# A change to a kernel

A Trainium2 kernel in raw Bass. Each change is traced through the code before it is run; then its result is given, and at the end why.

## The inputs

From the reference program:

~~~python
kernel_name = 'mk_conv_preact_d2_conv_nchw256_0340c3'
~~~

The reference program's inputs, by name, type and shape:

~~~text
x: float32 [8, 256, 128, 128]
L0_conv_w1: float32 [64, 256]
L0_conv_b1: float32 [64]
L0_conv_wd: float32 [64, 1, 3, 3]
L0_conv_bd: float32 [64]
L0_conv_w2: float32 [144, 64]
L0_conv_b2: float32 [144]
L1_conv_Wq: float32 [256, 256]
L1_conv_bq: float32 [256]
L1_conv_Wk: float32 [256, 256]
L1_conv_bk: float32 [256]
L1_conv_Wv: float32 [256, 256]
L1_conv_bv: float32 [256]
~~~

## The kernel

This version passes the check below. Parts that the changes do not touch are left out, as marked.

~~~python
from contextlib import ExitStack
import concourse.bass as bass
from concourse import mybir
F32 = mybir.dt.float32
BF16 = mybir.dt.bfloat16
FP16 = mybir.dt.float16
I32 = mybir.dt.int32
ALU = mybir.AluOpType
ACT = mybir.ActivationFunctionType
P = 128
IMAGES, CH, ROWS, COLS = 8, 256, 128, 128
HALVES = CH // P
PIX = ROWS * COLS
TAPS = 9
KW = 3
GROUPS = 16
GC = CH // GROUPS
CR = 64
NW = TAPS * GROUPS
BR = 4
NB = ROWS // BR
TAIL = 3
LOADS = ((NB - TAIL + 1) // 2, (NB - TAIL) // 2)
BP = BR * COLS
PADW = COLS + 2
RING = 8
ROWT = KW * CH
FILLS = BR * HALVES // 4
PAIRS = ROWS // 2
HEADS = 8
GN_EPS = 1e-5
KSUM_EPS = 1e-6
EXPONENT = 0x7F800000
TINY = 1e-30
W_RANGE = 512.0
BIAS_ROWS = 96
PARTS = 3
DEN_COLS = 32
def two_block_kernel(nc, x, w1t, b1, wd, bd, w2t, b2, wk, bk, wqv_in, bq, bv, ident_in, gmean_in, headmask_in, densel_in, partsel_in, headsel_in, out):
    x_v = x.rearrange("b (h p) r c -> b p h (r c)", p=P)
    out_v = out.rearrange("b (h p) r c -> b p h (r c)", p=P)
    with ExitStack() as ctx:
        def sb(name, shape, dt=F32):
            return ctx.enter_context(nc.sbuf_tensor(name, shape, dt))
        def sem(name):
            return ctx.enter_context(nc.semaphore(name))
        X = sb("X", [P, HALVES, PIX])
        w1_s = sb("w1_s", [P, HALVES, P])
        b1_s = sb("b1_s", [P, 1])
        wd_s = sb("wd_s", [P, TAPS])
        wdiag = sb("wdiag", [P, TAPS, P])
        zero_row = sb("zero_row", [P, PADW])
        bd_s = sb("bd_s", [P, 1])
        w2_s = sb("w2_s", [P, NW])
        wk_parts = sb("wk_parts", [P, 2, HALVES, CH], FP16)
        k_unscale = sb("k_unscale", [P, 2])
        bv_row = sb("bv_row", [1, CH])
        ident = sb("ident", [P, P])
        gmean = sb("gmean", [P, P])
        headmask = sb("headmask", [P, P])
        densel = sb("densel", [P, HALVES, DEN_COLS])
        partsel = sb("partsel", [P, 2])
        ones_bf = sb("ones_bf", [BIAS_ROWS, P], BF16)
        b2_parts = sb("b2_parts", [BIAS_ROWS, NW], BF16)
        k_parts = sb("k_parts", [BIAS_ROWS, CH], BF16)
        bq_s = sb("bq_s", [P, HALVES])
# ... lines 67 to 69 left out
        gn_mean = sb("gn_mean", [P, 2])
        gn_avg = sb("gn_avg", [P, 2])
        gn_dev = sb("gn_dev", [P, 2])
        gn_var = sb("gn_var", [P, 2])
        gn_ln = sb("gn_ln", [P, 2])
        gn_r0 = sb("gn_r0", [P, 2])
        gn_t = sb("gn_t", [P, 2])
        gn_rstd = sb("gn_rstd", [P, 2])
        gn_shift = sb("gn_shift", [P, 2])
        gn_neg = sb("gn_neg", [P, 2])
        xn = sb("xn", [P, 2, HALVES, BR, PADW])
        w_last = sb("w_last", [P, 2, GROUPS])
        y = sb("y", [P, 2, BR, PADW])
        y_last = sb("y_last", [CR, COLS])
        y2 = sb("y2", [P, 2, 2, COLS])
        place = sb("place", [P, 2 * KW * CH])
        sums = place[:, :].rearrange("p (s k c) -> p s k c", s=2, k=KW)
        wqv = place[:, 0:HALVES * 2 * CH].rearrange("p (h m) -> p h m", h=HALVES)
        arena = sb("arena", [P, RING * ROWT + 2 * TAPS * CH])
        xt = arena[:, 0:RING * ROWT]
        ring = xt.rearrange("p (r k c) -> p r k c", r=RING, k=KW)
        prod = arena[:, RING * ROWT:].rearrange("p (s k c) -> p s k c", s=2, k=TAPS)
        at = [0]
        def piece(n):
            at[0] += n
            return arena[:, at[0] - n:at[0]]
# ... lines 96 to 98 left out
        XO = CH + 1
# ... lines 100 to 106 left out
        ksum_row = piece(CH)[0:1, :]
        b2_row = piece(NW)[0:1, :]
        part_rest = piece(CH)[0:1, :]
        part_mid = piece(CH)[0:1, :].bitcast(BF16)[:, 0:CH]
# ... lines 111 to 132 left out
        ps = ctx.enter_context(nc.psum_tensor("ps", [P, 8, 512], F32))
        XT_BANK, W_BANK, INV_BANK = 0, 4, 6
        Y_BANK, Y2_BANK = 3, 3
        KZ_BANK, KT_BANK, KX_BANK = 0, 2, 4
        QZ_BANK, NUM_BANK, DEN_BANK, WIDE_BANK = 0, 4, 6, (7, 6)
        GN_BANK, SHIFT_BANK = 2, 6
        FOLD_BANK = 6
        const_loaded = sem("const_loaded")
# ... lines 141 to 153 left out
        y_halo = sem("y_halo")
        y_evac = sem("y_evac")
        y2_mm = sem("y2_mm")
        y2_evac = sem("y2_evac")
        xt_mm = sem("xt_mm")
        xt_evac = sem("xt_evac")
        ring_clear = sem("ring_clear")
        w_ready = sem("w_ready")
# ... lines 162 to 164 left out
        mult_done = sem("mult_done")
# ... lines 166 to 169 left out
        x1_done = sem("x1_done")
# ... lines 171 to 196 left out
        N_CONST = 15
        block = ctx.enter_context(nc.Block())
        def images(eng, image):
            with eng.Fori(0, IMAGES - 1) as i:
                image(i, False)
            image(IMAGES - 1, True)
        def block_steps(eng, step):
            for s in range(-2, 2):
                step(s, s % 2)
            with eng.Fori(1, NB // 2 - 2) as j:
                step(2 * j, 0)
                step(2 * j + 1, 1)
            for s in range(NB - 4, NB):
                step(s, s % 2)
        def ahead(s, n):
            return not isinstance(s, int) or 0 <= s + n < NB
        def first(s, n):
            return isinstance(s, int) and s < n
        @block.sync
        def _(sp):
# ... lines 217 to 222 left out
            def load(i, t, par):
                sp.dma_start(X[:, :, bass.ds(t * BP, BP)], x_v[i, :, :, bass.ds(t * BP, BP)]).then_inc(x_loaded[par], 16)
# ... lines 225 to 235 left out
            def image(i, last):
                def store(t, par):
                    sp.wait_ge(out_ready, NB * i + t + 1)
                    sp.dma_start(out_v[i, :, :, bass.ds(t * BP, BP)], X[:, :, bass.ds(t * BP, BP)]).then_inc(out_stored[par], 16)
                def next_load(t_half, par):
                    if not last:
                        sp.wait_ge(out_stored[par], 16 * (NB // 2 * i + t_half + 1))
                        sp.wait_ge(x_loaded[par], 16 * (LOADS[par] * (i + 1) + t_half))
                        load(i + 1, 2 * t_half + par, par)
                sp.wait_ge(x1_done, PAIRS * (i + 1))
                sp.dma_start(wqv, wqv_in.rearrange("(h p) n -> p h n", p=P)).then_inc(w_loaded, 16)
                sp.wait_ge(gn_ready, 2 * i + 2)
# ... lines 248 to 260 left out
                def place_tail(t):
                    if not last:
                        sp.wait_ge(out_stored[t % 2], 16 * (NB // 2 * i + t // 2 + 1))
                        sp.dma_start(X[:, :, t * BP:(t + 1) * BP], tail[:, t - (NB - TAIL), :, :]).then_inc(x_placed, 16)
# ... lines 265 to 275 left out
        def _(pool):
            def image(i, last):
                def add_products(s, par, r):
                    row = BR * s + r
                    pool.wait_ge(mult_two, ROWS * i + row + 1)
                    if not (first(s, 1) and r < 2):
                        pool.wait_ge(inv_ready, ROWS * i + row - 1)
                    nc.gpsimd.tensor_tensor(sums[:, r % 2, :, :], prod[:, r % 2, 0:KW, :], prod[:, r % 2, KW:2 * KW, :],
                                            ALU.add).then_inc(sum_two, 1)
                    pool.wait_ge(w_last_ready, ROWS * i + row + 1)
                    if not (first(s, 1) and r < 2):
                        pool.wait_ge(last_used, ROWS * i + row - 1)
                    if r % 2 == 1 and not (isinstance(s, int) and s == NB - 1 and r == BR - 1):
                        pool.wait_ge(xt_evac, FILLS * (NB * i + s) + r // 2 + 2)
                    if first(s, 1) and r == 0:
                        pool.wait_ge(xt_evac, FILLS * NB * i + 1)
                    slot = (BR * par + r + 1) % RING
                    nc.gpsimd.tensor_tensor(
                        prod[:, r % 2, TAPS - 1, :].rearrange("p (g c) -> p g c", c=GC),
                        w_last[:, r % 2, :].unsqueeze(2).to_broadcast([P, GROUPS, GC]),
                        ring[:, slot, KW - 1, :].rearrange("p (g c) -> p g c", c=GC), ALU.mult).then_inc(last_made, 1)
                    pool.wait_ge(mult_done, ROWS * i + row + 1)
                    pool.wait_ge(sum_two, ROWS * i + row + 1)
                    nc.gpsimd.tensor_tensor(sums[:, r % 2, 0, :], sums[:, r % 2, 0, :], prod[:, r % 2, 2 * KW, :],
                                            ALU.add).then_inc(sum_done, 1)
                def add_block(s, par):
                    for r in range(BR):
                        add_products(s, par, r)
# ... lines 304 to 310 left out
                def add_output(t):
                    xa = X[:, :, bass.ds(t * BP, BP)]
                    pool.wait_ge(num_read, NB * i + t + 1)
                    nc.gpsimd.tensor_tensor(xa, ratio[:, :, :], xa, ALU.add).then_inc(out_ready, 1)
                def q_sum(t, par):
                    for h in range(HALVES):
                        pool.wait_ge(q_relu_ready, 2 * (NB * i + t) + h + 1)
                        pool.wait_ge(ql_ready, 2 * (NB * i + t) + h + 1)
                        nc.gpsimd.tensor_tensor(q_sb[:, par, h, :], q_sb[:, par, h, :], q_act[:, par, h, :],
                                                ALU.add).then_inc(q_ready, 1)
# ... lines 321 to 331 left out
        def _(act):
            def gn_guess(n):
                act.wait_ge(gn_in, 3 * n + 3)
                nc.scalar.activation(gn_ln[:, :], gn_var[:, :], ACT.Ln)
                act.drain()
                nc.scalar.activation(gn_r0[:, :], gn_ln[:, :], ACT.Exp, scale=-0.5).then_inc(gn_root, 1)
            def normalise(i, b, par):
                if not first(b, 2):
                    act.wait_ge(xt_mm, FILLS * (NB * i + b - 1))
                for h in range(HALVES):
                    ins = nc.scalar.activation(
                        xn[:, par, h, :, 1:1 + COLS],
                        X[:, h, bass.ds(b * BP, BP)].rearrange("p (r c) -> p r c", r=BR),
                        ACT.Identity, bias=gn_shift[:, h:h + 1], scale=gn_rstd[:, h:h + 1])
                ins.then_inc(xn_ready, 1)
            def y_out(i, b, par):
                act.wait_ge(y_mm, NB * i + b + 1)
                yp = ps[:, Y_BANK, :].rearrange("p (r c) -> p r c", r=BR)
                def put(lo, dst, src):
                    return nc.scalar.activation(dst, src, ACT.Identity, bias=b1_s[lo:lo + CR, :])
                if first(b, 1):
                    nc.scalar.copy(y[0:CR, par, 0, :], zero_row[0:CR, :])
                else:
                    put(CR, y[CR:P, 1 - par, BR - 1:BR, 1:1 + COLS], yp[CR:P, 0:1, :]).then_inc(y_halo, 1)
                    nc.scalar.copy(y[0:CR, par, 0, 1:1 + COLS], y_last[:, :])
                put(0, y[0:CR, par, 1:BR, 1:1 + COLS], yp[0:CR, 0:BR - 1, :])
                put(CR, y[CR:P, par, 0:BR - 1, 1:1 + COLS], yp[CR:P, 1:BR, :])
                if not (isinstance(b, int) and b == 0):
                    act.drain()
                put(0, y_last[:, :], yp[0:CR, BR - 1, :]).then_inc(y_evac, 1)
                if isinstance(b, int) and b == NB - 1:
                    nc.scalar.copy(y[CR:P, par, BR - 1, :], zero_row[CR:P, :]).then_inc(y_halo, 1)
            def y2_out(i, b, par):
                act.wait_ge(y2_mm, NB * i + b + 1)
                nc.scalar.activation(y2[:, par, :, :], ps[:, Y2_BANK, 0:2 * COLS].rearrange("p (r c) -> p r c", r=2),
                                     ACT.Identity, bias=bd_s[:, :]).then_inc(y2_evac, 1)
            def xt_out(i, b, par):
                for f in range(FILLS):
                    if not first(b, 2):
                        act.wait_ge(mult_done, ROWS * i + BR * b - 5 + 2 * f)
                    if first(b, 1) and f == 0:
                        act.wait_ge(ring_clear, i + 1)
                    act.wait_ge(xt_mm, FILLS * (NB * i + b) + f + 1)
                    r = par * BR + 2 * f
                    nc.scalar.copy(ring[:, r:r + 2, :, :].rearrange("p r k c -> p (r k c)"),
                                   ps[:, XT_BANK:XT_BANK + 3, :].rearrange("p b n -> p (b n)")).then_inc(xt_evac, 1)
            def softplus_log(dst, z, scale=1.0, bias=0.0, z_read=None):
                ins = nc.scalar.activation(dst, z, ACT.Abs, scale=scale, bias=bias)
                if z_read is not None:
                    ins.then_inc(z_read, 1)
                act.drain()
                nc.scalar.activation(dst, dst, ACT.Exp, scale=-1.0)
                act.drain()
                return nc.scalar.activation(dst, dst, ACT.Ln, bias=1.0)
            nc.scalar.preload_act_table_set("natural_log_exp_and_others")
            act.wait_ge(init_done, 1)
            gn_guess(0)
            def image(i, last):
                act.wait_ge(gn_ready, 2 * i + 1)
                normalise(i, 0, 0)
                normalise(i, 1, 1)
                def step(s, par):
                    if isinstance(s, int) and s == 1:
                        act.wait_ge(x_placed, 16 * TAIL * (i + 1))
                    starts = isinstance(s, int) and s < 0
                    if ahead(s, 2):
                        y_out(i, s + 2, par)
                    if isinstance(s, int) and s == -2:
                        xt_out(i, 0, 0)
                    if ahead(s, 1):
                        if not starts:
                            xt_out(i, s + 1, 1 - par)
                        y2_out(i, s + 1, 1 - par)
                    if ahead(s, 3) and not (isinstance(s, int) and s == -2):
                        normalise(i, s + 3, 1 - par)
                block_steps(act, step)
                gn_guess(2 * i + 1)
                def k_pair(u, par):
                    act.wait_ge(kz_mm, PAIRS * i + u + 1)
                    if not first(u, 2):
                        act.wait_ge(k_ready, PAIRS * i + u - 1)
                    softplus_log(k_act[:, par, :], ps[:, KZ_BANK + par, :], k_unscale[:, 1:2]).then_inc(kl_ready, 1)
                    act.wait_ge(kt_mm, PAIRS * i + u + 1)
                    if not first(u, 2):
                        act.wait_ge(kx_done, PAIRS * i + u - 1)
                    nc.scalar.copy(xt_sb[:, par, :, 0:CH], ps[:, KT_BANK + par, :].rearrange("p (t m) -> p t m", t=2)
                                   ).then_inc(kt_evac, 1)
                k_pair(0, 0)
                k_pair(1, 1)
                with act.Fori(1, PAIRS // 2) as j:
                    k_pair(2 * j, 0)
                    k_pair(2 * j + 1, 1)
                def q_log(t, par):
                    for h in range(HALVES):
                        act.wait_ge(qz_mm, 2 * (NB * i + t) + h + 1)
                        softplus_log(q_act[:, par, h, :], ps[:, QZ_BANK + 2 * par + h, :],
                                     bias=q_bias[:, h:h + 1], z_read=qz_read).then_inc(ql_ready, 1)
                def wide_out(t):
                    for h in range(HALVES):
                        act.wait_ge(wide_mm, 2 * (NB * i + t) + h + 1)
                        if h == 0 and not first(t, 1):
                            act.wait_ge(num_read, NB * i + t)
                        nc.scalar.copy(rden_wide[:, h, :], ps[:, WIDE_BANK[h], :]).then_inc(wide_evac, 1)
                act.wait_ge(bias_ready, i + 1)
                q_log(0, 0)
                if not last:
                    act.wait_ge(fold_in, 3 * i + 3)
                    for k in range(TAIL):
                        t = NB - TAIL + k
                        act.dma_start(tail[:, k, :, :], x_v[i + 1, :, :, t * BP:(t + 1) * BP]).then_inc(tail_loaded, 16)
                q_log(1, 1)
                wide_out(0)
# ... lines 444 to 453 left out
        def _(dve):
            def stat(t):
                for h in range(HALVES):
                    nc.vector.bn_stats(stats[:, h, bass.ds(t, 1), :], X[:, h, bass.ds(t * BP, BP)])
            def stat_loaded(n, t, t_half, par):
                dve.wait_ge(x_loaded[par], 16 * (LOADS[par] * n + t_half + 1))
                stat(t)
            def groupnorm_start():
                dve.drain()
                for h in range(HALVES):
                    ins = nc.vector.bn_aggr(mean_var[:, h, :], stats[:, h, :, :].rearrange("p t s -> p (t s)"))
                ins.then_inc(gn_in, 1)
            def groupnorm_end(n, meanwhile=None):
                dve.wait_ge(gn_mm, 2 * n + 1)
                means = ps[:, GN_BANK, 0:4].rearrange("p (h s) -> p h s", h=2)
# ... lines 469 to 472 left out
                dve.drain()
                nc.vector.tensor_tensor(gn_dev[:, :], gn_dev[:, :], gn_dev[:, :], ALU.mult).then_inc(gn_in, 1)
                dve.wait_ge(gn_mm, 2 * n + 2)
                nc.vector.scalar_tensor_tensor(gn_var[:, :], ps[:, GN_BANK, 4:6], GN_EPS, gn_avg[:, :],
                                               ALU.add, ALU.add).then_inc(gn_in, 1)
                if meanwhile is not None:
                    meanwhile()
                dve.wait_ge(gn_root, n + 1)
                nc.vector.tensor_tensor(gn_t[:, :], gn_r0[:, :], gn_r0[:, :], ALU.mult)
                dve.drain()
                nc.vector.tensor_tensor(gn_t[:, :], gn_t[:, :], gn_var[:, :], ALU.mult)
                dve.drain()
                nc.vector.tensor_scalar(gn_t[:, :], gn_t[:, :], -0.5, 1.5, ALU.mult, ALU.add)
                dve.drain()
                nc.vector.tensor_tensor(gn_rstd[:, :], gn_r0[:, :], gn_t[:, :], ALU.mult)
                dve.drain()
                nc.vector.tensor_scalar(gn_neg[:, :], gn_mean[:, :], -1.0, None, ALU.mult)
                nc.vector.scalar_tensor_tensor(gn_shift[:, :], gn_mean[:, :], -1.0, gn_rstd[:, :],
                                               ALU.mult, ALU.mult).then_inc(gn_ready, 1)
            def in_parts(parts, row, n):
                dve.drain()
                nc.vector.tensor_copy(parts[0:1, 0:n], row)
                dve.drain()
                nc.vector.tensor_tensor(part_rest[:, 0:n], row, parts[0:1, 0:n], ALU.subtract)
                dve.drain()
                nc.vector.tensor_copy(part_mid[:, 0:n], part_rest[:, 0:n])
                dve.drain()
                nc.vector.tensor_copy(parts[32:33, 0:n], part_mid[:, 0:n])
                nc.vector.tensor_tensor(part_rest[:, 0:n], part_rest[:, 0:n], part_mid[:, 0:n], ALU.subtract)
                dve.drain()
                return nc.vector.tensor_copy(parts[64:65, 0:n], part_rest[:, 0:n])
            nc.vector.memset(y[:, :, :, :], 0.0)
            nc.vector.memset(b2_parts[:, :], 0.0)
            nc.vector.memset(k_parts[:, :], 0.0)
            nc.vector.memset(one_row, 1.0)
            nc.vector.memset(ones_bf[:, :], 1.0)
            nc.vector.memset(zero_row[:, :], 0.0)
            nc.vector.memset(xn[:, :, :, :, 0:1], 0.0)
            nc.vector.memset(xn[:, :, :, :, PADW - 1:PADW], 0.0)
            dve.wait_ge(const_loaded, 16 * N_CONST)
            for k in range(TAPS):
                nc.vector.tensor_scalar(wdiag[:, k, :], ident[:, :], wd_s[:, k:k + 1], None, ALU.mult)
            in_parts(b2_parts, b2_row[:, :], NW).then_inc(init_done, 1)
            nc.vector.tensor_reduce(w_max[:, :], wk_raw.rearrange("p h m -> p (h m)"), mybir.AxisListType.X, ALU.max,
                                    apply_absolute_value=True).then_inc(w_max_in, 1)
            dve.wait_ge(w_max_mm, 1)
            nc.vector.tensor_reduce(w_pow[:, 0:1], ps[0:1, GN_BANK, 0:P], mybir.AxisListType.X, ALU.max)
            dve.drain()
            nc.vector.tensor_scalar(w_pow[:, 0:1], w_pow[:, 0:1], TINY, None, ALU.max)
            dve.drain()
            nc.vector.tensor_scalar(w_pow[:, 0:1].bitcast(I32), w_pow[:, 0:1].bitcast(I32), EXPONENT, None, ALU.bitwise_and)
            dve.drain()
            nc.vector.tensor_scalar(w_pow[:, 1:2], w_pow[:, 0:1], 1.0 / W_RANGE, None, ALU.mult)
            dve.drain()
            nc.vector.reciprocal(w_pow[:, 0:1], w_pow[:, 1:2]).then_inc(w_max_in, 1)
            dve.wait_ge(w_max_mm, 2)
            nc.vector.tensor_copy(k_unscale[:, :], ps[:, GN_BANK, 0:2])
            dve.drain()
            nc.vector.tensor_scalar(wk_raw, wk_raw, k_unscale[:, 0:1], None, ALU.mult)
            nc.vector.tensor_scalar(bk_row, bk_row, k_unscale[0:1, 0:1], None, ALU.mult)
            dve.drain()
            nc.vector.tensor_copy(wk_parts[:, 0, :, :], wk_raw)
# ... lines 535 to 546 left out
            def image(i, last):
                def products(s, par, r):
                    row = BR * s + r
                    dve.wait_ge(w_ready, ROWS * i + row + 1)
                    if not (first(s, 1) and r < 2):
                        dve.wait_ge(sum_done, ROWS * i + row - 1)
                    nc.vector.tensor_copy(w_last[:, r % 2, :], ps[:, W_BANK + r % 2, NW - GROUPS:NW]).then_inc(w_last_ready, 1)
                    def multiply(lo, hi, slot):
                        kws = min(hi - lo, KW)
                        places = ring[:, slot:slot + (hi - lo + KW - 1) // KW, 0:kws, :]
                        return nc.vector.tensor_tensor(
                            prod[:, r % 2, lo:hi, :].rearrange("p k (g c) -> p (k g) c", c=GC),
                            ps[:, W_BANK + r % 2, GROUPS * lo:GROUPS * hi].unsqueeze(2).to_broadcast(
                                [P, GROUPS * (hi - lo), GC]),
                            places.rearrange("p r k (g c) -> p (r k g) c", c=GC), ALU.mult)
                    if first(s, 1) and r == 0:
                        dve.wait_ge(xt_evac, FILLS * NB * i + 1)
                    above = (BR * par + r - 1) % RING
                    if above == RING - 1:
                        multiply(0, KW, above)
                        multiply(KW, 2 * KW, 0).then_inc(mult_two, 1)
                    else:
                        multiply(0, 2 * KW, above).then_inc(mult_two, 1)
                    if r % 2 == 1 and not (isinstance(s, int) and s == NB - 1 and r == BR - 1):
                        dve.wait_ge(xt_evac, FILLS * (NB * i + s) + r // 2 + 2)
                    if not (first(s, 1) and r < 2):
                        dve.wait_ge(last_used, ROWS * i + row - 1)
                    multiply(2 * KW, TAPS - 1, (BR * par + r + 1) % RING).then_inc(mult_done, 1)
                def add_rows(s, pair):
                    q = 2 * s + pair
                    dve.wait_ge(inv_ready, ROWS * i + 2 * q + 2)
                    xa = X[:, :, bass.ds(q * 2 * COLS, 2 * COLS)]
                    nc.vector.tensor_tensor(xa, ps[:, INV_BANK + pair, :].rearrange("p (h n) -> p h n", h=2), xa,
                                            ALU.add).then_inc(x1_done, 1)
                def step(s, par):
                    if not ahead(s, 0):
                        return
                    products(s, par, 0)
                    products(s, par, 1)
                    if not first(s, 1):
                        add_rows(s - 1, 1)
                    products(s, par, 2)
                    if not first(s, 1):
                        dve.wait_ge(x1_done, PAIRS * i + 2 * s)
                        stat(s - 1)
                    if isinstance(s, int) and s == NB - 1:
                        nc.vector.memset(xt[:, 0:ROWT], 0.0)
                        dve.drain()
                    products(s, par, 3)
                    add_rows(s, 0)
                nc.vector.memset(ring[:, RING - 1, :, :], 0.0).then_inc(ring_clear, 1)
                dve.drain()
                dve.wait_ge(x_placed, 16 * TAIL * (i + 1))
                block_steps(dve, step)
                add_rows(NB - 1, 1)
                dve.drain()
                stat(NB - 1)
                groupnorm_start()
                groupnorm_end(2 * i + 1)
                nc.vector.memset(xt_sb[:, :, :, CH:XO], 1.0)
                def split_x(u, par):
                    if not first(u, 2):
                        dve.wait_ge(kt_mm, PAIRS * i + u - 1)
                    for h in range(HALVES):
                        nc.vector.tensor_scalar(xs[:, par, h, :], X[:, h, bass.ds(u * 2 * COLS, 2 * COLS)],
                                                gn_rstd[:, h:h + 1], gn_shift[:, h:h + 1], ALU.mult, ALU.add)
                    dve.drain()
                    nc.vector.tensor_copy(x_parts[:, par, 0, :, :], xs[:, par, :, :])
                    dve.drain()
                    nc.vector.tensor_tensor(x_parts[:, par, 1, :, :], xs[:, par, :, :], x_parts[:, par, 0, :, :],
                                            ALU.subtract).then_inc(xs_ready, 1)
                def k_sum(u, par):
                    dve.wait_ge(kl_ready, PAIRS * i + u + 1)
                    if not first(u, 2):
                        dve.wait_ge(kx_done, PAIRS * i + u - 1)
                    k = k_sb[:, par, :, :].rearrange("p t m -> p (t m)")
                    nc.vector.tensor_scalar(k, ps[:, KZ_BANK + par, :], k_unscale[:, 1:2], 0.0, ALU.mult, ALU.max)
                    dve.drain()
                    nc.vector.tensor_tensor(k, k, k_act[:, par, :], ALU.add).then_inc(k_ready, 1)
# ... lines 626 to 640 left out
                k_sum(PAIRS - 1, 1)
                dve.wait_ge(kx_done, PAIRS * (i + 1))
                for h in range(HALVES):
                    ins = nc.vector.tensor_copy(kx_sb[:, h, :], ps[:, KX_BANK + h, 0:XO])
# ... lines 645 to 657 left out
                def q_relu(t, par):
                    for h in range(HALVES):
                        dve.wait_ge(qz_read, 2 * (NB * i + t) + h + 1)
                        nc.vector.tensor_scalar(q_sb[:, par, h, :], ps[:, QZ_BANK + 2 * par + h, :], q_bias[:, h:h + 1], 0.0,
                                                ALU.add, ALU.max).then_inc(q_relu_ready, 1)
                def reciprocals(t):
                    dve.wait_ge(den_mm, NB * i + t + 1)
                    nc.vector.reciprocal(rden, ps[:, DEN_BANK, 0:P])
                    dve.drain()
                    nc.vector.tensor_copy(rden_high, rden)
                    dve.drain()
                    nc.vector.scalar_tensor_tensor(rden_rest, rden_high, partsel[:, 0:1], rden, ALU.mult, ALU.add)
                    dve.drain()
                    nc.vector.tensor_copy(rden_high, rden_rest)
                    dve.drain()
                    nc.vector.scalar_tensor_tensor(rden_parts, rden_high, partsel[:, 1:2], rden_rest,
                                                   ALU.mult, ALU.add).then_inc(rden_ready, 1)
                def output(t):
                    dve.wait_ge(num_mm, NB * i + t + 1)
                    dve.wait_ge(wide_evac, 2 * (NB * i + t + 1))
                    if not first(t, 1):
                        dve.wait_ge(out_ready, NB * i + t)
                    nc.vector.tensor_tensor(ratio[:, :, :], ps[:, NUM_BANK:NUM_BANK + 2, :], rden_wide[:, :, :],
                                            ALU.mult).then_inc(num_read, 1)
                LAG = 4
                q_relu(0, 0)
# ... lines 684 to 717 left out
        def _(pe):
            mm = nc.tensor.matmul
            def groupnorm(n):
                pe.wait_ge(gn_in, 3 * n + 1)
                mm(ps[:, GN_BANK, 0:4], gmean[:, :], mean_var[:, :, :].rearrange("p h s -> p (h s)"),
                   start=True, stop=True).then_inc(gn_mm, 1)
                pe.wait_ge(gn_in, 3 * n + 2)
                mm(ps[:, GN_BANK, 4:6], gmean[:, :], gn_dev[:, :], start=True, stop=True).then_inc(gn_mm, 1)
            pe.wait_ge(init_done, 1)
            pe.wait_ge(w_max_in, 1)
            mm(ps[0:1, GN_BANK, 0:P], w_max[:, :], ident[:, :], start=True, stop=True).then_inc(w_max_mm, 1)
            pe.wait_ge(w_max_in, 2)
            mm(ps[:, GN_BANK, 0:2], one_row, w_pow[:, :], start=True, stop=True).then_inc(w_max_mm, 1)
            groupnorm(0)
            def image(i, last):
                def y_of(b, par):
                    pe.wait_ge(xn_ready, NB * i + b + 1)
                    if not first(b, 1):
                        pe.wait_ge(y_evac, NB * i + b)
                    if not first(b, 2):
                        pe.wait_ge(y2_evac, NB * i + b - 1)
                    for h in range(HALVES):
                        ins = mm(ps[:, Y_BANK, :].rearrange("p (r c) -> p r c", r=BR), w1_s[:, h, :],
                                 xn[:, par, h, :, 1:1 + COLS], start=(h == 0), stop=(h == HALVES - 1))
                    ins.then_inc(y_mm, 1)
                def fill(b, par, f):
                    if not (first(b, 1) and f == 0):
                        pe.wait_ge(xt_evac, FILLS * (NB * i + b) + f)
                    for c in range(2 * KW * HALVES):
                        r, kw, h = 2 * f + c // (KW * HALVES), c // HALVES % KW, c % HALVES
                        ins = mm(ps[:, XT_BANK + c // 4, c % 4 * P:(c % 4 + 1) * P], xn[:, par, h, r, kw:kw + COLS], ident[:, :],
                                 start=True, stop=True, is_transpose=True)
                    ins.then_inc(xt_mm, 1)
                def depthwise(b, par):
                    pe.wait_ge(y_halo, NB * i + b + 1)
                    pe.wait_ge(y_evac, NB * (i + 1) if isinstance(b, int) and b == NB - 1 else NB * i + b + 2)
                    if not first(b, 1):
                        pe.wait_ge(y2_evac, NB * i + b)
                    for k in range(TAPS):
                        kh, kw = divmod(k, KW)
                        ins = mm(ps[:, Y2_BANK, 0:2 * COLS].rearrange("p (r c) -> p r c", r=2), wdiag[:, k, :],
                                 y[:, par, kh:kh + 2, kw:kw + COLS], start=(k == 0), stop=(k == TAPS - 1))
                    ins.then_inc(y2_mm, 1)
                def weights(s, par, r):
                    row = BR * s + r
                    if r == 0:
                        pe.wait_ge(y2_evac, NB * i + s + 1)
                    if not (first(s, 1) and r < 2):
                        pe.wait_ge(mult_done, ROWS * i + row - 1)
                    lo = CR * (r // 2)
                    mm(ps[:, W_BANK + r % 2, 0:NW], ones_bf[:, 0:P], b2_parts[:, :], start=True, stop=False)
                    mm(ps[:, W_BANK + r % 2, 0:NW], y2[lo:lo + CR, par, r % 2, :], w2_s[lo:lo + CR, :],
                       start=False, stop=True).then_inc(w_ready, 1)
                def gather_last(s, par, r):
                    pe.wait_ge(last_made, ROWS * i + BR * s + r + 1)
                    if not first(s, 1) and r % 2 == 0:
                        pe.wait_ge(x1_done, PAIRS * i + 2 * s + r // 2 - 1)
                    pe.wait_ge(mult_done, ROWS * i + BR * s + r + 1)
                    for h in range(HALVES):
                        o = h * 256 + (r % 2) * P
                        for k in (TAPS - 2, TAPS - 1):
                            ins = mm(ps[:, INV_BANK + r // 2, o:o + P], prod[:, r % 2, k, h * P:(h + 1) * P], ident[:, :],
                                     start=(r % 2 == 0 and h == 0 and k == TAPS - 2), stop=False, is_transpose=True)
                    ins.then_inc(last_used, 1)
                def gather(s, par, r):
                    pe.wait_ge(sum_done, ROWS * i + BR * s + r + 1)
                    for h in range(HALVES):
                        o = h * 256 + (r % 2) * P
                        for k in range(KW):
                            ins = mm(ps[:, INV_BANK + r // 2, o:o + P], sums[:, r % 2, k, h * P:(h + 1) * P], ident[:, :],
                                     start=False, stop=(r % 2 == 1 and h == 1 and k == KW - 1), is_transpose=True)
                    ins.then_inc(inv_ready, 1)
                def step(s, par):
                    now, before, nxt, nxt2 = ahead(s, 0), ahead(s, -1), ahead(s, 1), ahead(s, 2)
                    if not now:
                        y_of(s + 2, par)
                        if s == -2:
                            for f in range(FILLS):
                                fill(0, 0, f)
                        else:
                            depthwise(0, 0)
                        return
                    weights(s, par, 0)
                    if before:
                        gather_last(s - 1, 1 - par, 2)
                        gather(s - 1, 1 - par, 2)
                    if nxt2:
                        y_of(s + 2, par)
                    weights(s, par, 1)
                    if nxt:
                        fill(s + 1, 1 - par, 0)
                    if before:
                        gather_last(s - 1, 1 - par, 3)
                        gather(s - 1, 1 - par, 3)
                    weights(s, par, 2)
                    if nxt:
                        fill(s + 1, 1 - par, 1)
                    gather_last(s, par, 0)
                    gather(s, par, 0)
                    weights(s, par, 3)
                    if nxt:
                        depthwise(s + 1, 1 - par)
                    gather_last(s, par, 1)
                    gather(s, par, 1)
                block_steps(pe, step)
                for r in (2, 3):
                    gather_last(NB - 1, 1, r)
                    gather(NB - 1, 1, r)
                groupnorm(2 * i + 1)
                def k_of(u, par):
                    pe.wait_ge(xs_ready, PAIRS * i + u + 1)
                    if not first(u, 2):
                        pe.wait_ge(k_ready, PAIRS * i + u - 1)
                    for t in range(2):
                        z = ps[:, KZ_BANK + par, t * CH:(t + 1) * CH]
                        mm(z, ones_bf[:, 0:P], k_parts[:, :], start=True, stop=False)
                        for h in range(HALVES):
                            for xp, wp in ((0, 0), (0, 1), (1, 0)):
                                ins = mm(z, x_parts[:, par, xp, h, t * P:(t + 1) * P], wk_parts[:, wp, h, :],
                                         start=False, stop=(h == 1 and xp == 1))
                    ins.then_inc(kz_mm, 1)
                    if not first(u, 2):
                        pe.wait_ge(kt_evac, PAIRS * i + u - 1)
                    for t in range(2):
                        for h in range(HALVES):
                            o = t * CH + h * P
                            ins = mm(ps[:, KT_BANK + par, o:o + P], xs[:, par, h, t * P:(t + 1) * P], ident[:, :],
                                     start=True, stop=True, is_transpose=True)
                    ins.then_inc(kt_mm, 1)
                def kx_add(u, par):
                    pe.wait_ge(k_ready, PAIRS * i + u + 1)
                    pe.wait_ge(kt_evac, PAIRS * i + u + 1)
                    for t in range(2):
                        for h in range(HALVES):
                            ins = mm(ps[:, KX_BANK + h, 0:XO], k_sb[:, par, t, h * P:(h + 1) * P], xt_sb[:, par, t, :],
                                     start=(first(u, 1) and t == 0), stop=(isinstance(u, int) and u == PAIRS - 1 and t == 1))
                    ins.then_inc(kx_done, 1)
# ... lines 855 to 869 left out
                def q_of(t, par, h):
                    if not first(t, 2):
                        pe.wait_ge(q_ready, 2 * (NB * i + t) + h - 3)
                    z = ps[:, QZ_BANK + 2 * par + h, :]
                    for ih in range(HALVES):
                        ins = mm(z, wqv[:, ih, h * P:(h + 1) * P], X[:, ih, bass.ds(t * BP, BP)], start=(ih == 0), stop=(ih == 1))
                    ins.then_inc(qz_mm, 1)
# ... lines 877 to 897 left out
                def denominators(t, par):
                    pe.wait_ge(q_ready, 2 * (NB * i + t) + 2)
                    if not first(t, 1):
                        pe.wait_ge(wide_evac, 2 * (NB * i + t))
                    for h in range(HALVES):
                        for c in range(BR):
                            ins = mm(ps[32 * c:32 * c + DEN_COLS, DEN_BANK, 0:P], den_w[:, h, :],
                                     q_sb[:, par, h, c * P:(c + 1) * P], start=(h == 0), stop=(h == 1),
                                     tile_position=(0, 32 * c))
                    ins.then_inc(den_mm, 1)
                def numerators(t, par):
                    if not first(t, 1):
                        pe.wait_ge(num_read, NB * i + t)
                    for h in range(HALVES):
                        ins = mm(ps[:, NUM_BANK + h, :], kv_w[:, h, :], q_sb[:, par, h, :], start=True, stop=True)
                    ins.then_inc(num_mm, 1)
                def widen(t):
                    pe.wait_ge(rden_ready, NB * i + t + 1)
                    for h in range(HALVES):
                        for c in range(BR):
                            ins = mm(ps[:, WIDE_BANK[h], c * P:(c + 1) * P], headsel[:, c, h, :], rden_parts[:, :],
                                     start=True, stop=True)
                        ins.then_inc(wide_mm, 1)
                def c_step(t, par, more):
                    if more:
                        q_of(t + 1, 1 - par, 0)
                    denominators(t, par)
                    if more:
                        q_of(t + 1, 1 - par, 1)
                    numerators(t, par)
                    widen(t)
# ... lines 929 to 940 left out
_OUT = "out_dram"
def kernel(**inputs):
# ... lines 943 to 977 left out
    args = [nc.dram_tensor(k, v.shape, mybir.dt.from_np(v.dtype), kind="ExternalInput").ap() for k, v in arrays.items()]
    args.append(nc.dram_tensor(_OUT, (IMAGES, CH, ROWS, COLS), F32, kind="ExternalOutput").ap())
# ... lines 980 to 983 left out
~~~

## The check

Each version is built for the chip and then run in the instruction-level simulator with its race detector on. The run must end, and the outputs must be finite and agree with the reference within bounds. A version can fail by a data race, a semaphore race, a deadlock, NaN or inf, wrong values, a read of memory that it has not written, or a refusal by the build. The simulator fills memory that was never written with NaN and refuses most reads of bytes that still belong to an earlier tile.

## Change 1, to the kernel above

~~~diff
--- before.py
+++ after.py
@@ -48,7 +48,7 @@
         w1_s = sb("w1_s", [P, HALVES, P])
         b1_s = sb("b1_s", [P, 1])
         wd_s = sb("wd_s", [P, TAPS])
-        wdiag = sb("wdiag", [P, TAPS, P])
+        wdiag = sb("wdiag", [P, 2, KW, P])
         zero_row = sb("zero_row", [P, PADW])
         bd_s = sb("bd_s", [P, 1])
         w2_s = sb("w2_s", [P, NW])
@@ -79,7 +79,7 @@
         gn_neg = sb("gn_neg", [P, 2])
         xn = sb("xn", [P, 2, HALVES, BR, PADW])
         w_last = sb("w_last", [P, 2, GROUPS])
-        y = sb("y", [P, 2, BR, PADW])
+        y = sb("y", [P, 2, KW, PADW])
         y_last = sb("y_last", [CR, COLS])
         y2 = sb("y2", [P, 2, 2, COLS])
         place = sb("place", [P, 2 * KW * CH])
@@ -346,21 +346,21 @@
                 ins.then_inc(xn_ready, 1)
             def y_out(i, b, par):
                 act.wait_ge(y_mm, NB * i + b + 1)
-                yp = ps[:, Y_BANK, :].rearrange("p (r c) -> p r c", r=BR)
+                yp = ps[:, Y_BANK, 0:2 * COLS].rearrange("p (r c) -> p r c", r=2)
                 def put(lo, dst, src):
                     return nc.scalar.activation(dst, src, ACT.Identity, bias=b1_s[lo:lo + CR, :])
                 if first(b, 1):
                     nc.scalar.copy(y[0:CR, par, 0, :], zero_row[0:CR, :])
                 else:
-                    put(CR, y[CR:P, 1 - par, BR - 1:BR, 1:1 + COLS], yp[CR:P, 0:1, :]).then_inc(y_halo, 1)
+                    put(CR, y[CR:P, 1 - par, 2:3, 1:1 + COLS], yp[CR:P, 0:1, :]).then_inc(y_halo, 1)
                     nc.scalar.copy(y[0:CR, par, 0, 1:1 + COLS], y_last[:, :])
-                put(0, y[0:CR, par, 1:BR, 1:1 + COLS], yp[0:CR, 0:BR - 1, :])
-                put(CR, y[CR:P, par, 0:BR - 1, 1:1 + COLS], yp[CR:P, 1:BR, :])
+                put(CR, y[CR:P, par, 0:2, 1:1 + COLS], yp[CR:P, :, :])
+                put(0, y[0:CR, par, 1:3, 1:1 + COLS], yp[0:CR, :, :])
                 if not (isinstance(b, int) and b == 0):
                     act.drain()
-                put(0, y_last[:, :], yp[0:CR, BR - 1, :]).then_inc(y_evac, 1)
+                put(0, y_last[:, :], yp[0:CR, 1, :]).then_inc(y_evac, 1)
                 if isinstance(b, int) and b == NB - 1:
-                    nc.scalar.copy(y[CR:P, par, BR - 1, :], zero_row[CR:P, :]).then_inc(y_halo, 1)
+                    nc.scalar.copy(y[CR:P, par, 2, :], zero_row[CR:P, :]).then_inc(y_halo, 1)
             def y2_out(i, b, par):
                 act.wait_ge(y2_mm, NB * i + b + 1)
                 nc.scalar.activation(y2[:, par, :, :], ps[:, Y2_BANK, 0:2 * COLS].rearrange("p (r c) -> p r c", r=2),
@@ -502,6 +502,7 @@
                 dve.drain()
                 return nc.vector.tensor_copy(parts[64:65, 0:n], part_rest[:, 0:n])
             nc.vector.memset(y[:, :, :, :], 0.0)
+            nc.vector.memset(wdiag[:, :, :, :], 0.0)
             nc.vector.memset(b2_parts[:, :], 0.0)
             nc.vector.memset(k_parts[:, :], 0.0)
             nc.vector.memset(one_row, 1.0)
@@ -510,8 +511,16 @@
             nc.vector.memset(xn[:, :, :, :, 0:1], 0.0)
             nc.vector.memset(xn[:, :, :, :, PADW - 1:PADW], 0.0)
             dve.wait_ge(const_loaded, 16 * N_CONST)
-            for k in range(TAPS):
-                nc.vector.tensor_scalar(wdiag[:, k, :], ident[:, :], wd_s[:, k:k + 1], None, ALU.mult)
+            for half in range(2):
+                lane = slice(half * CR, (half + 1) * CR)
+                for e in range(2):
+                    for o in range(2):
+                        kh = 2 * e + half - o
+                        if not 0 <= kh < KW:
+                            continue
+                        for kw in range(KW):
+                            nc.vector.tensor_scalar(wdiag[lane, e, kw, o * CR:(o + 1) * CR], ident[lane, lane],
+                                                    wd_s[lane, kh * KW + kw:kh * KW + kw + 1], None, ALU.mult)
             in_parts(b2_parts, b2_row[:, :], NW).then_inc(init_done, 1)
             nc.vector.tensor_reduce(w_max[:, :], wk_raw.rearrange("p h m -> p (h m)"), mybir.AxisListType.X, ALU.max,
                                     apply_absolute_value=True).then_inc(w_max_in, 1)
@@ -586,13 +595,13 @@
                     if not first(s, 1):
                         add_rows(s - 1, 1)
                     products(s, par, 2)
-                    if not first(s, 1):
-                        dve.wait_ge(x1_done, PAIRS * i + 2 * s)
-                        stat(s - 1)
                     if isinstance(s, int) and s == NB - 1:
                         nc.vector.memset(xt[:, 0:ROWT], 0.0)
                         dve.drain()
                     products(s, par, 3)
+                    if not first(s, 1):
+                        dve.wait_ge(x1_done, PAIRS * i + 2 * s)
+                        stat(s - 1)
                     add_rows(s, 0)
                 nc.vector.memset(ring[:, RING - 1, :, :], 0.0).then_inc(ring_clear, 1)
                 dve.drain()
@@ -737,8 +746,10 @@
                     if not first(b, 2):
                         pe.wait_ge(y2_evac, NB * i + b - 1)
                     for h in range(HALVES):
-                        ins = mm(ps[:, Y_BANK, :].rearrange("p (r c) -> p r c", r=BR), w1_s[:, h, :],
-                                 xn[:, par, h, :, 1:1 + COLS], start=(h == 0), stop=(h == HALVES - 1))
+                        for half in range(2):
+                            lane = slice(half * CR, (half + 1) * CR)
+                            ins = mm(ps[lane, Y_BANK, 0:2 * COLS].rearrange("p (r c) -> p r c", r=2), w1_s[:, h, lane],
+                                     xn[:, par, h, 1 - half::2, 1:1 + COLS], start=(h == 0), stop=(h == HALVES - 1))
                     ins.then_inc(y_mm, 1)
                 def fill(b, par, f):
                     if not (first(b, 1) and f == 0):
@@ -753,21 +764,24 @@
                     pe.wait_ge(y_evac, NB * (i + 1) if isinstance(b, int) and b == NB - 1 else NB * i + b + 2)
                     if not first(b, 1):
                         pe.wait_ge(y2_evac, NB * i + b)
-                    for k in range(TAPS):
-                        kh, kw = divmod(k, KW)
-                        ins = mm(ps[:, Y2_BANK, 0:2 * COLS].rearrange("p (r c) -> p r c", r=2), wdiag[:, k, :],
-                                 y[:, par, kh:kh + 2, kw:kw + COLS], start=(k == 0), stop=(k == TAPS - 1))
+                    for e in range(2):
+                        for kw in range(KW):
+                            ins = mm(ps[:, Y2_BANK, 0:2 * COLS].rearrange("p (r c) -> p r c", r=2), wdiag[:, e, kw, :],
+                                     y[:, par, e:e + 2, kw:kw + COLS], start=(e == 0 and kw == 0),
+                                     stop=(e == 1 and kw == KW - 1))
                     ins.then_inc(y2_mm, 1)
-                def weights(s, par, r):
-                    row = BR * s + r
-                    if r == 0:
+                def weights(s, par, pair):
+                    row = BR * s + 2 * pair
+                    if pair == 0:
                         pe.wait_ge(y2_evac, NB * i + s + 1)
-                    if not (first(s, 1) and r < 2):
-                        pe.wait_ge(mult_done, ROWS * i + row - 1)
-                    lo = CR * (r // 2)
-                    mm(ps[:, W_BANK + r % 2, 0:NW], ones_bf[:, 0:P], b2_parts[:, :], start=True, stop=False)
-                    mm(ps[:, W_BANK + r % 2, 0:NW], y2[lo:lo + CR, par, r % 2, :], w2_s[lo:lo + CR, :],
-                       start=False, stop=True).then_inc(w_ready, 1)
+                    if not (first(s, 1) and pair == 0):
+                        pe.wait_ge(mult_done, ROWS * i + row)
+                    for r in range(2):
+                        mm(ps[:, W_BANK + r, 0:NW], ones_bf[:, 0:P], b2_parts[:, :], start=True, stop=False)
+                    for r in range(2):
+                        lane = slice(r * CR, (r + 1) * CR)
+                        mm(ps[:, W_BANK + r, 0:NW], y2[lane, par, pair, :], w2_s[lane, :],
+                           start=False, stop=True).then_inc(w_ready, 1)
                 def gather_last(s, par, r):
                     pe.wait_ge(last_made, ROWS * i + BR * s + r + 1)
                     if not first(s, 1) and r % 2 == 0:
@@ -801,24 +815,21 @@
                     if before:
                         gather_last(s - 1, 1 - par, 2)
                         gather(s - 1, 1 - par, 2)
+                        gather_last(s - 1, 1 - par, 3)
+                        gather(s - 1, 1 - par, 3)
                     if nxt2:
                         y_of(s + 2, par)
-                    weights(s, par, 1)
                     if nxt:
                         fill(s + 1, 1 - par, 0)
-                    if before:
-                        gather_last(s - 1, 1 - par, 3)
-                        gather(s - 1, 1 - par, 3)
-                    weights(s, par, 2)
-                    if nxt:
-                        fill(s + 1, 1 - par, 1)
+                    weights(s, par, 1)
                     gather_last(s, par, 0)
                     gather(s, par, 0)
-                    weights(s, par, 3)
                     if nxt:
                         depthwise(s + 1, 1 - par)
                     gather_last(s, par, 1)
                     gather(s, par, 1)
+                    if nxt:
+                        fill(s + 1, 1 - par, 1)
                 block_steps(pe, step)
                 for r in (2, 3):
                     gather_last(NB - 1, 1, r)
~~~

### Trace

1. Hunks in order.
 - `wdiag` becomes `[P, 2, KW, P]` and `y` becomes `[P, 2, KW, PADW]`; both shrink.
 - `y_out`: `yp` covers 256 columns of bank 3; slots are renumbered, the two puts swap, and the halo goes to slot 2. Touches `y_halo`, `y_evac`.
 - DVE setup: a `wdiag` memset, then half-lane `tensor_scalar` blocks.
 - DVE `step`: `stat(s - 1)` moves behind `products(s, par, 3)`.
 - `y_of`: four matmuls, split by output lane.
 - `depthwise`: six matmuls instead of nine.
 - `weights`: called per pair, writes banks 4 and 5, and increments `w_ready` twice.
 - PE `step`: gathers, fills and weights are reordered.

2. Which image row is in each slot? `xn[:, par, h, 1 - half::2, ...]` gives half 0 rows 1,3 and half 1 rows 0,2. Lower lanes: slot 0 is `y_last` (row -1), slots 1,2 are rows 1,3, so slot j is row 2j-1. Upper lanes: slots 0,1 are rows 0,2 and slot 2 is the next block's row 0, i.e. row 4, so slot j is row 2j. `y_last` takes `yp[0:CR, 1, :]`, row 3. The halo takes `yp[CR:P, 0:1, :]`, row 0. Both are right. At b=0 lower slot 0 is `zero_row`; at b=31 upper slot 2 is `zero_row`.

3. Does the new stencil give the same convolution? The output in lane half o, pair q is row 2q+o. With input slot q+e, the lower tap is (2(q+e)-1)-(2q+o)+1 = 2e-o, and the upper tap is 2e-o+1. The code has `kh = 2 * e + half - o`. For o=0: e=0 gives kh 0 and 1, e=1 gives 2 (and 3, skipped). For o=1: e=0 gives -1 (skipped) and 0, e=1 gives 1 and 2. Each output gets kh 0,1,2 once; skipped blocks stay zero from the memset. `weights` reads `y2[lane, par, pair, :]` with lane r, row 2·pair+r, matching `row = BR * s + 2 * pair`. This requires the 64 channels and weights to be duplicated on both halves; the old form, with both halves of `y`, `w2_s[lo:lo + CR]` and `b1_s[lo:lo + CR]` serving different rows of the same channels, requires it already.

4. DVE setup: are the new writes legal and ordered? Output, `ident[lane, lane]` and the `wd_s[lane, ...]` scalar all start at partition 0 or 64, so quadrants agree. The memset and the blocks are both DVE writes, with seven memsets between them; the queue is strict FIFO and each instruction writes through the same pipe, so the later write lands later. The stale case that the Trainium skill measures is a read after write, which is absent here. `in_parts` begins with `dve.drain()` before `init_done`, which PE awaits.

5. `y_of`: could one half's start destroy the other's sum? The outputs are `ps[0:64]` and `ps[64:128]` of bank 3. The Trainium skill's PSUM page puts the zero region at the bank times the written quadrants, so half 0 clears quadrants 0,1 and half 1 clears 2,3. Each lane accumulates h=0 then h=1. Column tiles may share a bank on disjoint partitions. No `tile_position` is given; `weights` already used a 64-partition operand at 64 without one, while `denominators` names it for output offsets. Inference from an output start at 64 is therefore a small residual doubt about the builder. Shapes: stationary 128x64, moving 2x128, output 64x256: legal. The final matmul carries `y_mm`, and matmuls complete in order.

6. Bank 3 and buffer `y`. `y_of(s+2)` waits for `y2_evac` s+1; `depthwise(s+1)` waits for `y_evac` s+3, so all reads of `yp` are over. `y_out(b)` writes `y[par]` after `y_mm` b+1; `depthwise(b-2)` is earlier on PE than `y_of(b)`, hence complete. Halo counts: b=1..31 plus the last copy, 32 per image, matching `NB * i + b + 1`. The `y_last` read and rewrite keep their drain. All slots and edge columns were zeroed once.

7. `weights` with two banks. Pair at row w waits for `mult_done` w, so rows up to w-1 are multiplied; these include the last readers of both banks. Row 6: count 6 means rows 4 and 5 done. `w_ready` gets row+1 at bank 4's end, row+2 at bank 5's, so DVE may read bank 4 while PE writes bank 5, a different bank. The row tiles 0-63 and 64-127 write different banks. At the first pair of an image bank 5 is now written earlier; its earlier use `NUM_BANK` was read by the same DVE instruction as bank 4's, so the protection that bank 4 had covers both.

8. Deadlock, middle step s=4. PE: `weights(4,0)` needs `mult_done` 16 and `y2_evac` 5. `products(3,3)` needs `xt_evac` 9, i.e. `fill(4,0)`, issued in step 3. Next `gather_last(3,2)`, `gather(3,2)`, `gather_last(3,3)`, `gather(3,3)` need Pool rows 14 and 15, whose `inv_ready` bounds are 13 and 14, gathers (3,0) and (3,1), already issued. `y_of(6)` needs `normalise(6)`, which needs `xt_mm` 10, `fill(4,1)`, the end of step 3. `fill(5,0)` needs `xt_evac` 10; `xt_out(4,1)` needs `mult_done` 13. `weights(4,1)` needs `mult_done` 18: `products(4,1)` needs `last_used` 16 (`gather_last(3,3)`, now placed before) and `xt_evac` 10. Met.

9. Continue. `gather_last(4,0)` needs `x1_done` 7, `add_rows(3,0)`, at DVE's step 3 end, using `inv_ready` 14. `depthwise(5)` needs `y_evac` 7, `y_out(6)`, ahead of `xt_out(5)` on ACT. `gather(4,1)` needs `sum_done` 18; Pool needs `xt_evac` 10 only. Then `fill(5,1)` needs `xt_evac` 11, from `xt_out(5,0)` with `mult_done` 15. `xt_out(5,1)` needs `mult_done` 17. `y2_out(5)` follows it, and `weights(5,0)` comes later on PE. No cycle. DVE `products(4,3)` needs `xt_evac` 11 from `fill(5,0)`, and `last_used` 18: both issued.

10. Ends. s=-2: `y_of(0)`, both fills; s=-1: `y_of(1)`, `depthwise(0)`; unchanged. s=30 issues `depthwise(31)` with `y_evac` 32 and `y_halo` 32 from `y_out(31)` at ACT step 29. s=31 has no fills, then gathers rows 2,3 after the loop.

11. Moved `stat`. `x1_done` 2s counts `add_rows(s-1,1)`, pair 2s-1, earlier in the same step: met. At s=31 the memset of ring slot 0 now directly follows `products(31,2)`, which reads slots 5,6,7; slot 0's readers, block 30 rows 0,1 and row (29,3) on DVE and on Pool, are older and covered by `sum_done`. `dve.drain()` precedes its read, and Pool's read waits for `w_last_ready` of row 127. `stat(31)` stays after the loop.

12. Weighing: geometry, banks, counts and issue order all close. The riskiest new access is the half-lane write of bank 3 in `y_of`, closed by `start=(h == 0)` acting per quadrant; only the builder's treatment of its column position is unseen. `weights` writing both banks closes on `mult_done, ROWS * i + row`. The forecast is a pass.

Verdict before the run: it passes the check (chance of passing: 87 in 100).

### Result

The version failed with a data race.

~~~text
RaceCondition: Single-core race (core 0)
WRITE(wdiag) without proper synchronization with prior op WRITE(wdiag) which is DVE instruction #2, but this WRITE is only synchronized with DVE instructions through #0.
Prior Instruction I-2135 : DVE Memset out=[dt.float32@wdiag_set:[[768, 128], [1, 768]]] mode=Const constant=0 
Current Instruction I-2144 : DVE TensorScalarPtr wait:S[const_loaded]>=240 out=[dt.float32@wdiag_set:[[768, 64], [1, 64]]] in=[dt.float32@ident_set:[[128, 64], [1, 64]], dt.float32@wd_s_set:[[9, 64], [1, 1]]] op0=AluOpType.mult reverse0=False op1=AluOpType.bypass reverse1=False apply_transpose=False is_tensor_scalar_addr=False is_scalar_tensor_tensor=False is_tensor_tensor_scan=False negate_second_output=False 
~~~

## Trying a fix

Step 4 cleared this pair on queue order. The message's prior WRITE, DVE instruction #2, is the new 768-element `wdiag` memset; the current `TensorScalarPtr` is the first half-lane block, 64 partitions by 64 elements, synchronized only through #0. A completion barrier must separate them; the DMA wait on `const_loaded` supplies none.

~~~diff
--- before.py
+++ after.py
@@ -512,4 +512,5 @@
             nc.vector.memset(xn[:, :, :, :, PADW - 1:PADW], 0.0)
             dve.wait_ge(const_loaded, 16 * N_CONST)
+            dve.drain()
             for half in range(2):
                 lane = slice(half * CR, (half + 1) * CR)
~~~

The drain completes the `wdiag` memset before any block overwrites part of it. The nine kh/kw taps over both output halves fill disjoint blocks, so they need no drain between them, and `in_parts` still drains before `init_done`. No semaphore count or space changes. The race stopped the run early, so the half-lane matmuls of `y_of` and the reordered PE steps have not run yet; recounting their waits shows no cycle, which favours a pass. Chance of passing: 88 in 100.

The patched version passed the check.

The run confirms that with `dve.drain()` ahead of the half-lane loop no race is left, and that the half-lane `y_of` and the reordered PE steps pass the check; the patched version was not run on a chip. The patch cures the fault and adds one wait in the setup, giving up no part of the change. It does not prove each hunk alone, such as the moved `stat(s - 1)`.

## Why change 1 failed

The deciding rule comes from the message itself: the checker does not take issue order as completion between two overlapping writes of DVE. Before the change, `wdiag` had no memset and the loop wrote each `wdiag[:, k, :]` once, so there was no pair to order.

A chip would likely give the right taps (not run). The Trainium skill's VectorE page measures that one intervening DVE op removes even a stale same-engine read; seven stand here. That measurement is of a read after write, so the harmlessness is inferred.

The trace in hindsight. Step 4 went wrong. It named the exact pair and closed it with "the queue is strict FIFO and each instruction writes through the same pipe, so the later write lands later". That turned issue order into completion order, then took the absence of a read after write as clearance. Counting seven memsets was correct but supplies no synchronization for the race detector.

The printed code showed the requirement. `b2_parts` is memset and later rewritten by `tensor_copy(parts[0:1, 0:n], row)`, and `in_parts` opens with `dve.drain()` between them. The `wdiag` pair had no such line. Step 4 cited the drain in `in_parts`, but that one comes after both writes.

The tap arithmetic of step 3 and the counts of steps 8 and 9 hold on recount. Step 12 carried the fault of step 4 on when it said that "issue order" closes. It ranked `y_of` as the riskiest access, yet the patched version passed with `y_of` unchanged.

To carry over. When a change makes an engine other than PE write the same bytes twice, as a memset under later partial writes does, look between the writes for a drain or for a semaphore wait that is met only after the first write has completed. Under this race detector neither queue order on such an engine nor a wait on a semaphore whose increment is not ordered after that write counts.
